# A change to a kernel

A Trainium2 kernel in Tile for eight cores. Each change is traced through the code before it is run; then its result is given, and at the end why.

## The inputs

From the reference program:

~~~python
kernel_name = 'mk_adaln_d1_jaxref_r8_c0fe92'
~~~

The reference program's inputs, by name, type and shape, before any split over the cores:

~~~text
L0_attn_hidden_states: bfloat16 [1, 2048, 512]
L0_attn_W_in: bfloat16 [2048, 512]
L0_attn_conv_w: bfloat16 [1024, 4]
L0_attn_conv_b: bfloat16 [1024]
L0_attn_Wx: bfloat16 [64, 1024]
L0_attn_dt_ln_w: bfloat16 [32]
L0_attn_b_ln_w: bfloat16 [16]
L0_attn_c_ln_w: bfloat16 [16]
L0_attn_Wdt: bfloat16 [1024, 32]
L0_attn_dt_bias: bfloat16 [1024]
L0_attn_A: bfloat16 [1024, 16]
L0_attn_D_param: bfloat16 [1024]
L0_attn_W_out: bfloat16 [512, 1024]
L0_ffn_W: bfloat16 [512, 512]
L0_ffn_b: bfloat16 [512]
L0_ffn_A: bfloat16 [512, 32]
L0_ffn_Bmat: bfloat16 [32, 512]
L0_ffn_LiMEs: bfloat16 [8, 32]
L0_c: bfloat16 [1, 512]
L0_wmod: bfloat16 [512, 3072]
~~~

## The kernel

This version passes the check below.

~~~python
from concourse import mybir
import concourse.bass as bass
from concourse.libnrt import CoreAddress
from concourse.replica_groups import get_dma_mask_from_physical, logical_to_physical_core_id
AF = mybir.ActivationFunctionType
OP = mybir.AluOpType
AX = mybir.AxisListType
ET = mybir.EngineType
BF = mybir.dt.bfloat16
F32 = mybir.dt.float32
H, D, N, R, L = 512, 1024, 16, 32, 2048
NCORE = 8
DC = D // NCORE
CHUNKS = [(0, 256), (256, 768), (1024, 1024)]
BLK = [256, 384, 512]
SHARD = ("core_a", "core_b", "hbm")
def input_shard_spec():
    return {
        "L0_attn_conv_w": (SHARD, None),
        "L0_attn_conv_b": (SHARD,),
        "L0_attn_Wx": (None, SHARD),
        "L0_attn_Wdt": (SHARD, None),
        "L0_attn_dt_bias": (SHARD,),
        "L0_attn_A": (SHARD, None),
        "L0_attn_D_param": (SHARD,),
        "L0_attn_W_out": (SHARD, None),
        "L0_ffn_W": (SHARD, None),
        "L0_ffn_b": (SHARD,),
        "L0_ffn_Bmat": (None, SHARD),
    }
def kernel(tc, ins, outs):
    nc = tc.nc
    G = [list(range(8))]
    x = ins["L0_attn_hidden_states"]
    out = outs[0]
    pid = nc.partition_id()
    from contextlib import ExitStack
    with ExitStack() as es:
        cp = es.enter_context(tc.sbuf_pool(name="const", bufs=1))
        wk = es.enter_context(tc.sbuf_pool(name="work", bufs=2))
        big = es.enter_context(tc.sbuf_pool(name="big", bufs=1))
        rg = es.enter_context(tc.sbuf_pool(name="ring", bufs=3))
        ps = es.enter_context(tc.psum_pool(name="ps", bufs=3))
        psw = es.enter_context(tc.psum_pool(name="psw", bufs=2))
        psx = es.enter_context(tc.psum_pool(name="psx", bufs=1))
        psy = es.enter_context(tc.psum_pool(name="psy", bufs=1))
        es.enter_context(tc.manual_schedule(engines={ET.PE, ET.Activation, ET.DVE, ET.Pool, ET.SP}))
        def row(ap1d):
            return ap1d.unsqueeze(0)
        def col(ap1d):
            return ap1d.unsqueeze(1)
        cpx = es.enter_context(tc.sbuf_pool(name="xch", bufs=1))
        moda = cpx.tile([128, 8, 2], F32, name="moda")
        hfall = big.tile([128, N * 514], BF, name="hfall", tag="hs")
        hf = []
        hf2 = big.tile([128, 4096], BF, name="hf2")
        for c, (base, T) in enumerate(CHUNKS):
            v = hf2[:] if c == 2 else hfall[:, base * 4:(base + T) * 4]
            hf.append(v.rearrange("p (r k a t) -> p r k a t", r=8, k=4, a=2))
        rps = [cpx.tile([64, 8, T // 8], BF, name=f"rp{c}") for c, (b_, T) in enumerate(CHUNKS)]
        bcd = [nc.dram_tensor(f"bcd{c}", [64, 2, 8, T // 16], BF) for c, (b_, T) in enumerate(CHUNKS)]
        dts = [cpx.tile([32, 2, 8, T // 16], BF, name=f"dt{c}") for c, (b_, T) in enumerate(CHUNKS)]
        plA = cpx.tile([128, 8, 512], BF, name="plA")
        plB = cpx.tile([128, 8, 424], BF, name="plB")
        yrs = [cpx.tile([128, 8, 128], BF, name=f"yr{g}") for g in range(2)]
        mr = cpx.tile([128, 8, 2], F32, name="mr")
        dsts = [[moda[:]], [hf[0]], [hf[1]], [hf[2]]]
        for c in range(3):
            dsts += [[rps[c][:]], [bcd[c][:, :, :, :], dts[c][:]]]
        dsts += [[plA[:]], [yrs[0][:]], [yrs[1][:]], [mr[:]], [plB[:]]]
        XMOD, XH, XA, XN, XW, XY, XM = 0, (1, 2, 3), (4, 6, 8), (5, 7, 9), (10, 14), (11, 12), 13
        cm = tc.collective(replica_groups=G, shared_outs=[d for l in dsts for d in l], sems=len(dsts))
        cc = cm.__enter__()
        def xsend(i, *sends):
            inc = 0
            for dst, src, kw in sends:
                inc += cc.remote_dma_broadcast_einops(dst, src, remote_sem=cc.sems[i], **kw)
            cc.wait_inc(cc.sems[i], inc, acquire=dsts[i])
        xt = [cp.tile([128, H], BF, name=f"xt{g}") for g in range(2)]
        own = [(0, 0), (0, 32), (1, 0)]
        for c, (base, T) in enumerate(CHUNKS):
            To = T // NCORE
            g, off = own[c]
            nc.sync.dma_start(out=xt[g][off:off + To, :], in_=x[0, bass.ds(pid * To + base, To), :])
        cT = cp.tile([128, 4], BF, name="cT")
        nc.scalar.dma_start(out=cT[:], in_=ins["L0_c"][0, :].rearrange("(k p) -> p k", p=128))
        wm = ins["L0_wmod"].rearrange("(k p) m -> p k m", p=128)
        wmc = cp.tile([128, 2, 4, 128], BF, name="wmc")
        for j in range(2):
            nc.scalar.dma_start(out=wmc[:, j, :, :], in_=wm[:, :, bass.ds(pid * 128 + 1536 * j, 128)])
        W_in = ins["L0_attn_W_in"]
        wnat = cp.tile([128, 2, H], BF, name="wnat")
        for j in range(2):
            nc.sync.dma_start(out=wnat[:, j, :], in_=W_in[bass.ds(pid * DC + D * j, DC), :])
        identf = cp.tile([128, 128], F32, name="identf")
        nc.gpsimd.memset(identf[:], 1.0)
        nc.gpsimd.affine_select(out=identf[:], in_=identf[:], compare_op=OP.is_equal, fill=0.0,
                                base=0, pattern=[[-1, 128]], channel_multiplier=1)
        ident = cp.tile([128, 128], BF, name="ident")
        nc.vector.tensor_copy(ident[:], identf[:])
        small = cp.tile([128, 4 + 1 + 1 + N], BF, name="small")
        nc.sync.dma_start(out=small[:, 0:4], in_=ins["L0_attn_conv_w"][:, :])
        nc.sync.dma_start(out=small[:, 4:5], in_=col(ins["L0_attn_conv_b"][:]))
        wx = cp.tile([64, DC], BF, name="wx")
        nc.sync.dma_start(out=wx[:], in_=ins["L0_attn_Wx"][:, :])
        nc.sync.dma_start(out=small[:, 5:6], in_=col(ins["L0_attn_D_param"][:]))
        nc.sync.dma_start(out=small[:, 6:6 + N], in_=ins["L0_attn_A"][:, :])
        wdt = cp.tile([128, R], BF, name="wdt")
        nc.sync.dma_start(out=wdt[:], in_=ins["L0_attn_Wdt"][:, :])
        dtb = cp.tile([1, DC], BF, name="dtb")
        nc.sync.dma_start(out=dtb[:], in_=row(ins["L0_attn_dt_bias"][:]))
        lnw = cp.tile([64, 1], BF, name="lnw")
        nc.gpsimd.dma_start(out=lnw[0:32, :], in_=col(ins["L0_attn_dt_ln_w"][:]))
        nc.gpsimd.dma_start(out=lnw[32:48, :], in_=col(ins["L0_attn_b_ln_w"][:]))
        nc.gpsimd.dma_start(out=lnw[48:64, :], in_=col(ins["L0_attn_c_ln_w"][:]))
        mhalf = cp.tile([128, 1], F32, name="mhalf")
        nc.gpsimd.memset(mhalf[:], -0.5)
        blk = cp.tile([64, 64], BF, name="blk")
        nc.gpsimd.memset(blk[:], 1.0 / 16)
        nc.gpsimd.memset(blk[0:32, 0:32], 1.0 / 32)
        nc.gpsimd.memset(blk[0:32, 32:64], 0.0)
        nc.gpsimd.memset(blk[32:64, 0:32], 0.0)
        nc.gpsimd.affine_select(out=blk[32:64, 32:48], in_=blk[32:64, 32:48], compare_op=OP.is_ge, fill=0.0,
                                base=15, pattern=[[0, 16]], channel_multiplier=-1)
        nc.gpsimd.affine_select(out=blk[32:64, 48:64], in_=blk[32:64, 48:64], compare_op=OP.is_ge, fill=0.0,
                                base=-16, pattern=[[0, 16]], channel_multiplier=1)
        def ln_stats(src):
            st = wk.tile([128, 6], F32, name="bnst")
            nc.vector.bn_stats(st[:], src[:])
            mv = wk.tile([128, 2], F32, name="bnmv")
            nc.vector.bn_aggr(mv[:], st[:])
            rs = wk.tile([128, 1], F32, name="bnrs")
            nc.vector.tensor_scalar(rs[:], mv[:, 1:2], 1e-5, None, OP.add)
            nc.gpsimd.tensor_tensor(rs[:], rs[:], mhalf[:, 0:1], OP.pow)
            return mv, rs
        def ln_apply(src, mv, rs, nb=1):
            xn = wk.tile([128, H], BF, name="xn")
            w = H // nb
            for b in range(nb):
                nc.vector.tensor_scalar(xn[:, b * w:(b + 1) * w], src[:, b * w:(b + 1) * w], mv[:, 0:1], rs[:],
                                        OP.subtract, OP.mult)
            return xn
        def transpose4(xn):
            p = ps.tile([128, 4, 128], BF, tag="m", name="ptr")
            for k in range(4):
                nc.tensor.transpose(p[:, k, :], xn[:, k * 128:(k + 1) * 128], ident[:])
            return p
        nc.scalar.preload_act_table_set("silu_and_others")
        ce = cp.tile([128, 4], F32, name="ce")
        nc.scalar.activation(ce[:], cT[:], AF.Silu)
        wo_n = cp.tile([64, D], BF, name="wo_n")
        wf_n = cp.tile([64, H], BF, name="wf_n")
        wmr = cp.tile([128, 4, 2, 64], BF, name="wmr")
        fa = cp.tile([128, 4, R], BF, name="fa")
        bro = cp.tile([1, 64], BF, name="bro")
        bmo = cp.tile([R, 64], BF, name="bmo")
        li = cp.tile([8, R], BF, name="li")
        nc.scalar.dma_start(out=wmr[:, :, 0, :], in_=wm[:, :, bass.ds(pid * 64 + 2 * H, 64)])
        nc.scalar.dma_start(out=wmr[:, :, 1, :], in_=wm[:, :, bass.ds(pid * 64 + 5 * H, 64)])
        nc.scalar.dma_start(out=wo_n[:], in_=ins["L0_attn_W_out"][:, :])
        nc.scalar.dma_start(out=wf_n[:], in_=ins["L0_ffn_W"][:, :])
        nc.scalar.dma_start(out=li[:], in_=ins["L0_ffn_LiMEs"][:, :])
        def tail_loads():
            nc.sync.dma_start(out=fa[:], in_=ins["L0_ffn_A"].rearrange("(k p) d -> p k d", p=128))
            nc.sync.dma_start(out=bro[:], in_=row(ins["L0_ffn_b"][:]))
            nc.sync.dma_start(out=bmo[:], in_=ins["L0_ffn_Bmat"][:, :])
        ones = cp.tile([128, 512], BF, name="ones")
        nc.vector.memset(ones[:], 1.0)
        eps6 = cp.tile([64, 1], F32, name="eps6")
        nc.vector.memset(eps6[:], 1e-6)
        eps5 = cp.tile([128, 1], F32, name="eps5")
        nc.vector.memset(eps5[:], 1e-5)
        upre = big.tile([128, 2, 2 + L // 2], BF, name="upre")
        nc.vector.memset(upre[:, :, 0:2], 0.0)
        S_tiles = [hfall[:, 4096:4096 + N * 130].rearrange("p (n t) -> p n t", n=N), big.tile([128, N, 386], BF, name="S1", tag="Sb")]
        nc.vector.memset(S_tiles[0][:, :, 0:1], 0.0)
        def hf_out(c, p):
            To = CHUNKS[c][1] // NCORE
            off = own[c][1]
            ho = wk.tile([128, 4, 2, To // 2], BF, name=f"ho{c}", bufs=1)
            nc.vector.tensor_copy(ho[:], p[:, :, off:off + To].rearrange("p k (t a) -> p k a t", a=2))
            return ho
        def hf_view(c, k):
            return hf[c][:, :, k, :, :].rearrange("p r a t -> p a r t")
        def h_send(c, ho):
            xsend(XH[c], (hf[c], ho[:], dict(repeat="R p k a t -> S p R k a t")))
        def warm(n):
            pwm = psw.tile([128, 512], F32, name="w")
            for i in range(n):
                nc.tensor.matmul(pwm[:], ident[:], ones[:], start=True, stop=True)
        warm(7)
        st0 = ln_stats(xt[0])
        scv = cp.tile([128, 4], BF, name="scv")
        nc.vector.tensor_copy(scv[:], ce[:])
        st1 = ln_stats(xt[1])
        pmod = ps.tile([128, 2], F32, tag="m", name="pmod")
        for j in range(2):
            for k in range(4):
                nc.tensor.matmul(pmod[:, j:j + 1], wmc[:, j, k, :], scv[:, k:k + 1], start=(k == 0), stop=(k == 3))
        mown = cp.tile([128, 2], F32, name="mown")
        nc.vector.tensor_copy(mown[:], pmod[:])
        xsend(XMOD, (moda[:], mown[:], dict(repeat="R p e -> S p R e")))
        warm(2)
        xn0 = ln_apply(xt[0], *st0)
        p0 = transpose4(xn0)
        ho0 = hf_out(0, p0)
        h_send(0, ho0)
        ho1 = hf_out(1, p0)
        h_send(1, ho1)
        wTr = cp.tile([128, 2, 4, 128], BF, name="wTr")
        def w_in(j, copy):
            p = ps.tile([128, 4, 128], BF, tag="m", name="ptr")
            for k in range(4):
                nc.tensor.transpose(p[:, k, :], wnat[:, j, k * 128:(k + 1) * 128], ident[:])
            copy(wTr[:, j, :, :], p[:])
        w_in(0, nc.scalar.copy)
        xn1 = ln_apply(xt[1], *st1)
        smf = cp.tile([128, 6 + N], F32, name="smf")
        nc.vector.tensor_copy(smf[:], small[:, 0:6 + N])
        ncb = cp.tile([128, 1], F32, name="ncb")
        nc.vector.tensor_scalar(ncb[:], small[:, 4:5], -1.0, None, OP.mult)
        ca1 = cp.tile([128, 4], F32, name="ca1")
        nc.vector.tensor_scalar(ca1[:], moda[:, 4:8, 0], 1.0, None, OP.add)
        wT = cp.tile([128, 2, 4, 128], BF, name="wT")
        for k in range(4):
            nc.vector.tensor_scalar(wT[:, 0, k, :], wTr[:, 0, k, :], ca1[:, k:k + 1], None, OP.mult)
        sab = cp.tile([128, 2, 4], BF, name="sab")
        nc.vector.tensor_copy(sab[:, 0, :], moda[:, 0:4, 0])
        nc.vector.tensor_tensor(sab[:, 1, :], moda[:, 0:4, 0], sab[:, 0, :], OP.subtract)
        bu = cp.tile([128, 2], F32, name="bu")
        def w_bias(j):
            pbu = ps.tile([128, 1], F32, tag="m", name="pbu")
            for i in range(8):
                nc.tensor.matmul(pbu[:], wTr[:, j, i % 4, :], sab[:, i // 4, i % 4:i % 4 + 1],
                                 start=(i == 0), stop=(i == 7))
            nc.vector.tensor_copy(bu[:, j:j + 1], pbu[:])
        p1 = transpose4(xn1)
        pwx = ps.tile([128, 64], BF, tag="m", name="ptr")
        nc.tensor.transpose(pwx[:], wx[:], ident[0:64, 0:64])
        wxT = cp.tile([128, 64], BF, name="wxT")
        nc.scalar.copy(wxT[:], pwx[:])
        ho2 = hf_out(2, p1)
        lnwf = cp.tile([64, 1], F32, name="lnwf")
        nc.vector.tensor_copy(lnwf[:], lnw[:])
        dconv = cp.tile([128, 4, 128], BF, name="dconv")
        for k in range(4):
            nc.gpsimd.tensor_scalar(dconv[:, k, :], identf[:], smf[:, k:k + 1], None, OP.mult)
        h_send(2, ho2)
        Af = smf[:, 6:6 + N]
        dD = cp.tile([128, 128], BF, name="dD")
        nc.gpsimd.tensor_scalar(dD[:], identf[:], smf[:, 5:6], None, OP.mult)
        wdtT = cp.tile([R, DC], BF, name="wdtT")
        us = [big.tile([128, 2, T // 2], BF, name=f"u{c}") for c, (b_, T) in enumerate(CHUNKS)]
        gs_ = [big.tile([128, T], BF, name=f"g{c}") for c, (b_, T) in enumerate(CHUNKS)]
        pps = [big.tile([64, T], BF, name=f"pp{c}", tag=("pp" if c < 1 else f"pp{c}")) for c, (b_, T) in enumerate(CHUNKS)]
        def inproj(c, j, b, pool=None):
            B = BLK[c]
            p = psx.tile([128, B], F32, name="x") if pool is psx else ps.tile([128, B], F32, tag="m", name="pu")
            for k in range(4):
                v = hf_view(c, k)
                if c:
                    v = v[:, b, :, :]
                nc.tensor.matmul(p[:], wT[:, j, k, :], v, start=(k == 0), stop=(k == 3))
            return p
        def u_evict(c, b, p, eng="act"):
            base, T = CHUNKS[c]
            Tp, pb = T // 2, base // 2
            if c == 0:
                dst, src = upre[:, :, 2:2 + Tp], p[:].rearrange("p (a t) -> p a t", a=2)
            else:
                dst, src = upre[:, b, 2 + pb:2 + pb + Tp], p[:]
            if eng == "act":
                nc.scalar.activation(dst, src, AF.Identity, bias=bu[:, 0:1])
            else:
                nc.vector.tensor_scalar(dst, src, bu[:, 0:1], None, OP.add)
        def conv(c, a, pool=None):
            base, T = CHUNKS[c]
            Tp = T // 2
            q = 2 + base // 2
            E, O = upre[:, 0, :], upre[:, 1, :]
            taps = [[(0, O, -2), (1, E, -1), (2, O, -1), (3, E, 0)],
                    [(0, E, -1), (1, O, -1), (2, E, 0), (3, O, 0)]]
            p = psx.tile([128, Tp], F32, name="x") if pool is psx else ps.tile([128, Tp], F32, tag="m", name="pc")
            for i, (k, s, d) in enumerate(taps[a]):
                nc.tensor.matmul(p[:], dconv[:, k, :], s[:, q + d:q + d + Tp], start=(i == 0), stop=(i == 3))
            return p
        def u_silu(c, a, p):
            nc.scalar.activation(us[c][:, a, :], p[:], AF.Silu, bias=smf[:, 4:5])
        ues = {}
        def u_exp(c, a, p):
            ues[a] = wk.tile([128, CHUNKS[c][1] // 2], F32, name="ue", tag="t2k", bufs=3)
            nc.scalar.activation(ues[a][:], p[:], AF.Exp, scale=-1.0, bias=ncb[:])
            nc.vector.tensor_scalar(ues[a][:], ues[a][:], 1e19, None, OP.min)
        def u_ln(a):
            nc.scalar.activation(ues[a][:], ues[a][:], AF.Ln, bias=1.0)
        def u_sig(a):
            nc.scalar.activation(ues[a][:], ues[a][:], AF.Exp, scale=-1.0)
        def u_fin(c, a, p):
            nc.vector.scalar_tensor_tensor(out=us[c][:, a, :], in0=p[:], scalar=smf[:, 4:5], in1=ues[a][:],
                                           op0=OP.add, op1=OP.mult)
        def g_silu(c, b, p):
            B = BLK[c]
            nc.scalar.activation(gs_[c][:, b * B:(b + 1) * B], p[:], AF.Silu, bias=bu[:, 1:2])
        def ssm_mm(c):
            T, B = CHUNKS[c][1], BLK[c]
            uf = us[c][:].rearrange("p a t -> p (a t)")
            pl_ = []
            for b in range(T // B):
                p = ps.tile([64, B], F32, tag="m", name="pss")
                nc.tensor.matmul(p[:], wxT[:], uf[:, b * B:(b + 1) * B], start=True, stop=True)
                pl_.append(p)
            return pl_
        def ssm_copy(c, pl_, eng):
            B = BLK[c]
            for b, p in enumerate(pl_):
                if eng == "act":
                    nc.scalar.copy(pps[c][:, b * B:(b + 1) * B], p[:])
                else:
                    nc.vector.tensor_copy(pps[c][:, b * B:(b + 1) * B], p[:])
        def ssm_partial(c, eng):
            ssm_copy(c, ssm_mm(c), eng)
        def a2a_send(c):
            xsend(XA[c], (rps[c][:].rearrange("p r (a t) -> p r a t", a=2),
                          pps[c][:].rearrange("p (a s t) -> p a s t", a=2, s=8),
                          dict(rearrange="R p a S t -> S p R a t")))
        praws, sqs, pmss, rss, nrms = {}, {}, {}, {}, {}
        def ssm_sum(c):
            To = CHUNKS[c][1] // 8
            praws[c] = ps.tile([64, To], F32, tag="m", name="praw")
            for r in range(8):
                nc.tensor.matmul(praws[c][:], ident[0:64, 0:64], rps[c][:, r, :], start=(r == 0), stop=(r == 7))
        def ssm_raw(c):
            To = CHUNKS[c][1] // 8
            raw = wk.tile([64, To], F32, name=f"raw{c}", bufs=1)
            nc.vector.tensor_copy(raw[:], praws[c][:])
            praws[c] = raw
        def ssm_sq(c):
            sqs[c] = wk.tile([64, CHUNKS[c][1] // 8], BF, name=f"sq{c}", bufs=1)
            nc.scalar.activation(sqs[c][:], praws[c][:], AF.Square)
        def ssm_ms(c):
            To = CHUNKS[c][1] // 8
            pmss[c] = ps.tile([64, To], F32, tag="m", name="pms")
            nc.tensor.matmul(pmss[c][:], blk[:], sqs[c][:], start=True, stop=True)
        def ssm_rs(c):
            rss[c] = wk.tile([64, CHUNKS[c][1] // 8], F32, name=f"rs{c}", bufs=1)
            nc.scalar.activation(rss[c][:], pmss[c][:], AF.Ln, bias=eps6[:])
            nc.scalar.activation(rss[c][:], rss[c][:], AF.Exp, scale=-0.5)
        def ssm_nrm(c):
            nrms[c] = wk.tile([64, CHUNKS[c][1] // 8], BF, name=f"nrm{c}", bufs=1)
            nc.vector.scalar_tensor_tensor(out=nrms[c][:], in0=praws[c][:], scalar=lnwf[:], in1=rss[c][:],
                                           op0=OP.mult, op1=OP.mult)
        def ag_send(c):
            nv = nrms[c][:].rearrange("p (a t) -> p a t", a=2)
            kw = dict(repeat="R p a t -> S p a R t")
            xsend(XN[c], (bcd[c][:, :, :, :], nv, kw), (dts[c][:], nv[0:32], kw))
        deltas, dus, dss = {}, {}, {}
        def alloc_delta(c):
            T = CHUNKS[c][1]
            deltas[c] = big.tile([128, T], F32, name="delta", bufs=2)
            dus[c] = big.tile([128, T], BF, name="du", bufs=2)
            dss[c] = big.tile([128, T // 2], F32, name="dsum", bufs=2)
        zp_ = {}
        def dt_proj(c, b):
            B = BLK[c]
            dtf = dts[c][:].rearrange("p a r t -> p (a r t)")
            p = ps.tile([128, B], F32, tag="m", name="pz")
            nc.tensor.matmul(p[:], dtb[:], ones[0:1, 0:B], start=True, stop=False)
            nc.tensor.matmul(p[:], wdtT[:], dtf[:, b * B:(b + 1) * B], start=False, stop=True)
            zp_[c, b] = [p, None]
        def softplus(c, *blocks):
            for b in blocks:
                zp_[c, b][1] = wk.tile([128, BLK[c]], F32, name="spt", tag="t2k", bufs=3)
                nc.scalar.activation(zp_[c, b][1][:], zp_[c, b][0][:], AF.Abs)
            for b in blocks:
                t = zp_[c, b][1]
                nc.scalar.activation(t[:], t[:], AF.Exp, scale=-1.0)
            for b in blocks:
                t = zp_[c, b][1]
                nc.scalar.activation(t[:], t[:], AF.Ln, bias=1.0)
        def mk_delta(c, b):
            p, t = zp_[c, b]
            sl = slice(b * BLK[c], (b + 1) * BLK[c])
            nc.vector.scalar_tensor_tensor(out=deltas[c][:, sl], in0=p[:], scalar=0.0, in1=t[:],
                                           op0=OP.max, op1=OP.add)
        def mk_du(c, b, eng):
            sl = slice(b * BLK[c], (b + 1) * BLK[c])
            eng.tensor_tensor(dus[c][:, sl], deltas[c][:, sl], us[c][:].rearrange("p a t -> p (a t)")[:, sl], OP.mult)
        def mk_ds(c):
            T = CHUNKS[c][1]
            nc.gpsimd.tensor_tensor(dss[c][:], deltas[c][:, 0:T // 2], deltas[c][:, T // 2:T], OP.add)
        steps = []
        for c, (base, T) in enumerate(CHUNKS):
            w = 1024 // T
            for n in range(0, N, w):
                steps.append((c, n, w))
        NS = len(steps)
        first = [0, 4, 20]
        bt_, ct_, aeos, Ps, bs, ws, qs, qcs, scs = {}, {}, {}, {}, {}, {}, {}, {}, {}
        btct = {}
        def load_row(s, r0, nm, bufs):
            c, n, w = steps[s]
            T = CHUNKS[c][1]
            t = rg.tile([128, w, T], BF, name=nm, bufs=bufs)
            nc.sync.dma_start(out=t[:], in_=bass.AP(bcd[c], (r0 + n) * T, [[0, 128], [T, w], [1, T]]))
            return t
        def A_b(s):
            bt_[s] = load_row(s, 32, "Bt", 4)
        def A_c(s):
            ct_[s] = load_row(s, 48, "Ct", 6)
        def A_bc(c):
            T = CHUNKS[c][1]
            bt = wk.tile([16, T // 2], BF, name="bt16", bufs=1)
            ct = wk.tile([16, T // 2], BF, name="ct16", bufs=1)
            nc.sync.dma_start(out=bt[:], in_=bass.AP(bcd[c], 32 * T, [[T, 16], [1, T // 2]]))
            nc.sync.dma_start(out=ct[:], in_=bass.AP(bcd[c], 48 * T, [[T, 16], [1, T // 2]]))
            btct[c] = (bt, ct)
        def B_exp(s):
            c, n, w = steps[s]
            T = CHUNKS[c][1]
            aeos[s] = rg.tile([128, w, T], BF, name="aeo", bufs=5)
            Ps[s] = rg.tile([128, w, T // 2], F32, name="P", bufs=4)
            for i in range(w):
                nc.scalar.activation(aeos[s][:, i, :], deltas[c][:], AF.Exp, scale=Af[:, n + i:n + i + 1])
            for i in range(w):
                nc.scalar.activation(Ps[s][:, i, :], dss[c][:], AF.Exp, scale=Af[:, n + i:n + i + 1])
        def C_b(s):
            c, n, w = steps[s]
            T = CHUNKS[c][1]
            bs[s] = rg.tile([128, w, T], BF, name="b", bufs=3)
            nc.vector.tensor_tensor(bs[s][:], dus[c][:].unsqueeze(1).to_broadcast([128, w, T]), bt_[s][:],
                                    OP.mult)
        def C_w(s):
            c, n, w = steps[s]
            T = CHUNKS[c][1]
            Tp = T // 2
            w2 = rg.tile([128, w, Tp], BF, name="w2", bufs=2)
            nc.vector.tensor_tensor(w2[:], aeos[s][:, :, Tp:T], bs[s][:, :, 0:Tp], OP.mult)
            ws[s] = psw.tile([128, w, Tp], F32, name="w")
            nc.tensor.matmul(ws[s][:], ident[:], bs[s][:, :, Tp:T], start=True, stop=False)
            nc.tensor.matmul(ws[s][:], ident[:], w2[:], start=False, stop=True)
        Sc = {}
        def D_scan(s):
            c, n, w = steps[s]
            Tp = CHUNKS[c][1] // 2
            if s in first:
                if c < 2:
                    Sc[c] = S_tiles[c]
                else:
                    Sc[c] = big.tile([128, N, 514], BF, name="S2", tag="hs")
                if c:
                    ppT = CHUNKS[c - 1][1] // 2
                    nc.vector.tensor_copy(Sc[c][:, :, 0:1], Sc[c - 1][:, :, ppT:ppT + 1])
            S = Sc[c]
            for i in range(w):
                nc.vector.tensor_tensor_scan(S[:, n + i, 1:Tp + 1], Ps[s][:, i, :], ws[s][:, i, :], S[:, n + i, 0:1],
                                             OP.mult, OP.add)
        def E_q(s):
            c, n, w = steps[s]
            Tp = CHUNKS[c][1] // 2
            qs[s] = rg.tile([128, w, Tp], BF, name="q", bufs=4)
            nc.vector.tensor_tensor(qs[s][:], aeos[s][:, :, 0:Tp], Sc[c][:, n:n + w, 0:Tp], OP.mult)
        def F_sc(s, eng):
            c, n, w = steps[s]
            T = CHUNKS[c][1]
            Tp = T // 2
            scs[s] = rg.tile([128, w, Tp], BF, name="sc", bufs=4)
            eng.tensor_tensor(scs[s][:], Sc[c][:, n:n + w, 1:Tp + 1], ct_[s][:, :, Tp:T], OP.mult)
        def F_qc(s, eng):
            c, n, w = steps[s]
            Tp = CHUNKS[c][1] // 2
            qcs[s] = rg.tile([128, w, Tp], BF, name="qc", bufs=4)
            eng.tensor_tensor(qcs[s][:], qs[s][:], ct_[s][:, :, 0:Tp], OP.mult)
        ys = {}
        dcbs = {}
        def cb_pre(c):
            Tp = CHUNKS[c][1] // 2
            bt, ct = btct[c]
            cb = wk.tile([16, Tp], BF, name="cb16", bufs=1)
            nc.vector.tensor_tensor(cb[:], bt[:], ct[:], OP.mult)
            pcb = ps.tile([128, Tp], F32, tag="m", name="pcb")
            nc.tensor.matmul(pcb[:], ones[0:16, 0:128], cb[:], start=True, stop=True)
            dcbs[c] = pcb
        def cb_post(c):
            Tp = CHUNKS[c][1] // 2
            dcb = wk.tile([128, Tp], BF, name="dcb", bufs=1)
            nc.vector.tensor_tensor(dcb[:], dcbs[c][:], dus[c][:, 0:Tp], OP.mult)
            dcbs[c] = dcb
        def y_init(c):
            Tp = CHUNKS[c][1] // 2
            ys[c] = [psy.tile([128, Tp], F32, name=f"y{a}") for a in range(2)]
            for a in range(2):
                nc.tensor.matmul(ys[c][a][:], dD[:], us[c][:, a, :], start=True, stop=False)
            nc.tensor.matmul(ys[c][0][:], ident[:], dcbs[c][:], start=False, stop=False)
        def G_y(s):
            c, n, w = steps[s]
            for a, t in ((1, scs[s]), (0, qcs[s])):
                for i in range(w):
                    nc.tensor.matmul(ys[c][a][:], ident[:], t[:, i, :], start=False, stop=(n + i == N - 1))
        y2 = [big.tile([128, 1024], BF, name=f"y2_{g}", tag=f"y2_{g}") for g in range(2)]
        def y_out(c):
            base, T = CHUNKS[c]
            Tp = T // 2
            g, o = (0, base) if c < 2 else (1, 0)
            for a in ((0, 1) if c < 2 else (1, 0)):
                nc.vector.tensor_tensor(y2[g][:, o:o + T].rearrange("p (t a) -> p a t", a=2)[:, a, :], ys[c][a][:],
                                        gs_[c][:, a * Tp:(a + 1) * Tp], OP.mult)
        tw = {}
        pl = cp.tile([128, 936], BF, name="pl")
        nc.gpsimd.memset(pl[:, 800:936], 0.0)
        wk_bm = cp.tile([R, 64], F32, name="bmh")
        def w_gate1(h):
            if h == 0:
                tw["slo"] = cp.tile([128, 4], F32, name="slo")
                nc.vector.tensor_tensor(tw["slo"][:], ce[:], scv[:], OP.subtract)
                tw["srep"] = wk.tile([128, 8, 128], BF, name="srep", tag="t2k", bufs=3)
            v = (ce, tw["slo"])[h]
            for k in range(4):
                nc.vector.tensor_scalar(tw["srep"][:, 4 * h + k, :], ones[:, 0:128], v[:, k:k + 1], None, OP.mult)
        def w_gate2():
            p = psw.tile([128, 2, 64], F32, tag="w", name="pg")
            for k in range(8):
                nc.tensor.matmul(p[:], tw["srep"][:, k, :], wmr[:, k % 4, :, :], start=(k == 0), stop=(k == 7))
            tw["pg"] = p
        def w_gate3():
            p = tw["pg"]
            pgs = wk.tile([128, 2, 64], F32, name="pgs", bufs=1)
            nc.vector.tensor_copy(pgs[:], p[:])
            sg = wk.tile([128, 2, 64], F32, name="gsg", bufs=1)
            nc.vector.tensor_scalar(sg[:], pgs[:], 0.0, 2.0, OP.is_ge, OP.mult)
            mag = wk.tile([128, 2, 64], F32, name="gmag", bufs=1)
            nc.vector.scalar_tensor_tensor(out=mag[:], in0=pgs[:], scalar=-1.0, in1=pgs[:], op0=OP.mult, op1=OP.max)
            nc.vector.tensor_scalar(mag[:], mag[:], 0.25, None, OP.max)
            go = wk.tile([128, 2, 64], F32, name="go", bufs=1)
            nc.vector.scalar_tensor_tensor(out=go[:], in0=sg[:], scalar=-1.0, in1=mag[:], op0=OP.add, op1=OP.mult)
            tw["go"] = go
            tw["cb"] = cp.tile([128, 4], F32, name="cb1")
            nc.vector.tensor_scalar(tw["cb"][:], moda[:, 4:8, 1], 1.0, None, OP.add)
        def w_trans1():
            p = psw.tile([128, 8, 64], BF, tag="w", name="ptr")
            for k in range(8):
                nc.tensor.transpose(p[:, k, :], wo_n[:, k * 128:(k + 1) * 128], ident[0:64, 0:64])
            tw["p1"] = p
        def w_evict1():
            nc.vector.tensor_tensor(pl[:, 0:512].rearrange("p (k o) -> p k o", k=8), tw["p1"][:],
                                    tw["go"][:, 0:1, :].to_broadcast([128, 8, 64]), OP.mult)
        def w_trans2():
            p = psx.tile([128, 5, 64], BF, tag="x", name="ptr")
            for k in range(4):
                nc.tensor.transpose(p[:, k, :], wf_n[:, k * 128:(k + 1) * 128], ident[0:64, 0:64])
            nc.tensor.transpose(p[0:R, 4, 0:8], li[:], ident[0:8, 0:8])
            tw["p2"] = p
        def w_evict2():
            go, p = tw["go"], tw["p2"]
            nc.vector.tensor_tensor(pl[:, 512:768].rearrange("p (k o) -> p k o", k=4), p[:, 0:4, :],
                                    go[:, 1:2, :].to_broadcast([128, 4, 64]), OP.mult)
            nc.vector.tensor_copy(pl[:, 768:800].rearrange("p (k o) -> p k o", k=4), p[:, 0:4, 0:8])
            tw["liT"] = cp.tile([R, 8], BF, name="liT")
            nc.vector.tensor_copy(tw["liT"][:], p[0:R, 4, 0:8])
        def w_evict3():
            go = tw["go"]
            nc.gpsimd.tensor_tensor(pl[0:1, 800:864], bro[:], go[0:1, 1, :], OP.mult)
            nc.gpsimd.tensor_scalar(wk_bm[:], bmo[:], 0.5, None, OP.mult)
            nc.gpsimd.tensor_tensor(pl[0:R, 864:928], wk_bm[:], go[0:R, 1, :], OP.mult)
            nc.gpsimd.tensor_copy(pl[0:1, 928:936], bro[:, 0:8])
        def w_send(i):
            if i == 0:
                xsend(XW[0], (plA[:], pl[:, 0:512], dict(repeat="R p f -> S p R f")))
            else:
                xsend(XW[1], (plB[:], pl[:, 512:936], dict(repeat="R p f -> S p R f")))
        woT = plA[:].rearrange("p r (k o) -> p k r o", k=8)
        wfT = plB[:, :, 0:256].rearrange("p r (k o) -> p k r o", k=4)
        wf8 = plB[:, 0, 256:288].rearrange("p (k o) -> p k o", k=4)
        brow = plB[0:1, :, 288:352]
        bms = plB[0:R, :, 352:416]
        brow8 = plB[0:1, 0, 416:424]
        x1s = [cp.tile([128, H], F32, name=f"x1_{g}") for g in range(2)]
        zts = [cp.tile([R, 128], BF, name=f"zt_{g}") for g in range(2)]
        mx = cp.tile([128, 2], F32, name="mx")
        hsl = cp.tile([128, 16], F32, name="hsl")
        tt = [{}, {}]
        def t_send(g):
            kw = dict(rearrange="R p S t -> S p R t")
            if g == 0:
                xsend(XY[0], (yrs[0][:, :, 0:32], y2[0][:, 0:256].rearrange("p (s t) -> p s t", s=8), kw),
                      (yrs[0][:, :, 32:128], y2[0][:, 256:1024].rearrange("p (s t) -> p s t", s=8), kw))
            else:
                xsend(XY[1], (yrs[1][:], y2[1][:].rearrange("p (s t) -> p s t", s=8), kw))
        def t_oproj(g, lo, hi):
            if lo == 0:
                tt[g]["X"] = (psx if g == 0 else psw).tile([128, 512], F32, name=("x" if g == 0 else "w"))
                nc.tensor.matmul(tt[g]["X"][:], ident[:], xt[g][:], start=True, stop=False)
            for r in range(lo, hi):
                nc.tensor.matmul(tt[g]["X"][:], yrs[g][:, r, :], woT[:, r, :, :], start=False, stop=(r == 7))
        def t_ln1(g):
            X = tt[g]["X"]
            st = wk.tile([128, 6], F32, name="bnst")
            nc.vector.bn_stats(st[:], X[:])
            mv = wk.tile([128, 2], F32, name="bnmv")
            nc.vector.bn_aggr(mv[:], st[:])
            rs = wk.tile([128, 1], F32, name="bnrs")
            nc.scalar.activation(rs[:], mv[:, 1:2], AF.Ln, bias=eps5[:])
            nc.scalar.activation(rs[:], rs[:], AF.Exp, scale=-0.5)
            tt[g]["st"] = (mv, rs)
        def t_ln2(g):
            xn = ln_apply(tt[g]["X"], *tt[g]["st"], nb=2)
            pt = []
            for h in range(2):
                p = ps.tile([128, 2, 128], BF, tag="m", name="ptr")
                for k in range(2):
                    nc.tensor.transpose(p[:, k, :], xn[:, (2 * h + k) * 128:(2 * h + k + 1) * 128], ident[:])
                pt += [p[:, 0, :], p[:, 1, :]]
            tt[g]["pt"] = pt
        def t_mod(g):
            pt = tt[g]["pt"]
            hT = [wk.tile([128, 128], BF, name=f"hT{g}_{k}", bufs=1) for k in range(4)]
            for k in range(4):
                if g == 0 or k < 2:
                    nc.scalar.activation(hT[k][:], pt[k], AF.Identity, scale=tw["cb"][:, k:k + 1],
                                         bias=moda[:, k, 1:2])
                else:
                    nc.vector.tensor_scalar(hT[k][:], pt[k], tw["cb"][:, k:k + 1], moda[:, k, 1:2],
                                            OP.mult, OP.add)
            tt[g]["hT"] = hT
            nc.scalar.copy(x1s[g][:], tt[g]["X"][:])
        def t_z(g):
            hT = tt[g]["hT"]
            pz = ps.tile([R, 128], F32, tag="m", name="pzt")
            for k in range(4):
                nc.tensor.matmul(pz[:], fa[:, k, :], hT[k][:], start=(k == 0), stop=(k == 3))
            pa = ps.tile([64, 16], F32, tag="m", name="pa")
            for k in range(4):
                nc.tensor.matmul(pa[:, 0:8], hT[k][:].rearrange("p (t a) -> p a t", a=2)[:, 1, :],
                                 wf8[:, k, :], start=(k == 0), stop=False)
            nc.tensor.matmul(pa[:, 0:8], ones[0:1, 0:64], brow8, start=False, stop=True)
            tt[g]["pa"] = pa
            nc.scalar.copy(zts[g][:], pz[:])
        def t_anchor(g):
            pa = tt[g]["pa"]
            nc.tensor.matmul(pa[:, 8:16], zts[g][:].rearrange("p (t a) -> p a t", a=2)[:, 1, :], tw["liT"][:],
                             start=True, stop=True)
            nc.vector.tensor_reduce(mx[64 * g:64 * g + 64, :], pa[:].rearrange("p (s e) -> p s e", s=2), axis=AX.X,
                                    op=OP.max, apply_absolute_value=True)
            nc.vector.tensor_copy(hsl[64 * g:64 * g + 64, :], pa[:])
        def t_h(g, lo=0, hi=5):
            hT = tt[g]["hT"]
            if lo == 0:
                tt[g]["F"] = (psx if g == 0 else psw).tile([128, 512], F32, name=("x" if g == 0 else "w"))
            for k in range(lo, min(hi, 4)):
                nc.tensor.matmul(tt[g]["F"][:], hT[k][:], wfT[:, k, :, :], start=(k == 0), stop=False)
            if hi == 5:
                nc.tensor.matmul(tt[g]["F"][:], ones[0:1, 0:128], brow, start=False, stop=False)
        p = inproj(0, 0, 0)
        w_bias(0)
        u_evict(0, 0, p)
        w_in(1, nc.vector.tensor_copy)
        for k in range(4):
            nc.vector.tensor_scalar(wT[:, 1, k, :], wTr[:, 1, k, :], ca1[:, k:k + 1], None, OP.mult)
        pc = [conv(0, a) for a in range(2)]
        for a in range(2):
            u_silu(0, a, pc[a])
        w_bias(1)
        p = inproj(0, 1, 0, psx)
        g_silu(0, 0, p)
        nc.scalar.preload_act_table_set("natural_log_exp_and_others")
        w_gate1(0)
        ssm_partial(0, "dve")
        a2a_send(0)
        w_gate1(1)
        for b in range(2):
            u_evict(1, b, inproj(1, 0, b), "dve")
        ssm_sum(0)
        ssm_sq(0)
        ssm_ms(0)
        ssm_rs(0)
        ssm_nrm(0)
        ag_send(0)
        pc = [conv(1, a, (psx, None)[a]) for a in range(2)]
        for a in range(2):
            u_exp(1, a, pc[a])
        pwd = ps.tile([R, DC], BF, tag="m", name="ptr")
        nc.tensor.transpose(pwd[:], wdt[:], ident[:])
        nc.vector.tensor_copy(wdtT[:], pwd[:])
        w_gate2()
        for a in range(2):
            u_ln(a)
        w_trans1()
        w_gate3()
        A_b(0)
        A_c(0)
        A_b(1)
        A_bc(0)
        for s in range(1, 4):
            A_c(s)
            if s < 3:
                A_b(s + 1)
        tail_loads()
        alloc_delta(0)
        dt_proj(0, 0)
        softplus(0, 0)
        for a in range(2):
            u_sig(a)
        w_evict1()
        pu2 = [inproj(2, 0, 0)]
        mk_delta(0, 0)
        mk_ds(0)
        mk_du(0, 0, nc.vector)
        B_exp(0)
        C_b(0)
        for a in range(2):
            u_fin(1, a, pc[a])
        p = ssm_mm(1)
        C_w(0)
        ssm_copy(1, p, "dve")
        a2a_send(1)
        C_b(1)
        B_exp(1)
        B_exp(2)
        bg = {s: [] for s in range(NS + 3)}
        def at(s, f, *a):
            bg[s].append(lambda: f(*a))
        held = {}
        def hold(key, f, *a):
            held[key] = f(*a)
        at(0, ssm_sum, 1)
        at(0, ssm_sq, 1)
        at(0, ssm_ms, 1)
        at(0, ssm_rs, 1)
        def norm1():
            ssm_nrm(1)
            ag_send(1)
            for f, i in ((A_b, 4), (A_bc, 1), (A_c, 4), (A_b, 5)):
                f(i)
        def delta1():
            for b in range(2):
                mk_delta(1, b)
            mk_ds(1)
            for b in range(2):
                mk_du(1, b, nc.vector)
        at(1, norm1)
        at(3, delta1)
        at(1, alloc_delta, 1)
        for b in range(2):
            at(1, dt_proj, 1, b)
        at(1, softplus, 1, 0, 1)
        at(0, lambda: u_evict(2, 0, pu2[0], "dve"))
        at(0, lambda: pu2.append(inproj(2, 0, 1)))
        at(1, lambda: u_evict(2, 1, pu2[1], "dve"))
        for a in range(2):
            at(4, lambda a=a: hold(("c", a), conv, 2, a))
        for b in range(2):
            at(5, lambda b=b: hold(("g", b), inproj, 1, 1, b, (psx, ps)[b]))
        def visit():
            nc.scalar.preload_act_table_set("silu_and_others")
            for a in range(2):
                u_silu(2, a, held["c", a])
            for b in range(2):
                g_silu(1, b, held["g", b])
            nc.scalar.preload_act_table_set("natural_log_exp_and_others")
        at(6, visit)
        at(7, ssm_partial, 2, "act")
        at(8, a2a_send, 2)
        at(10, ssm_sum, 2)
        at(10, ssm_sq, 2)
        at(10, ssm_ms, 2)
        at(11, ssm_rs, 2)
        at(12, ssm_nrm, 2)
        at(12, ag_send, 2)
        at(15, alloc_delta, 2)
        for b in range(2):
            at(15, dt_proj, 2, b)
            at(15 + b, softplus, 2, b)
            at(16 + b, mk_delta, 2, b)
        at(17, mk_ds, 2)
        for b in range(2):
            at(17, mk_du, 2, b, (nc.vector, nc.gpsimd)[b])
        at(8, w_trans2)
        at(9, w_evict2)
        at(10, w_evict3)
        at(9, w_send, 0)
        at(18, w_send, 1)
        def last_gates():
            nc.scalar.preload_act_table_set("silu_and_others")
            for b in range(2):
                g_silu(2, b, inproj(2, 1, b))
            nc.scalar.preload_act_table_set("natural_log_exp_and_others")
        at(33, last_gates)
        for c in range(3):
            s0 = first[c]
            at(s0, cb_pre, c)
            at(s0 + 1, cb_post, c)
            if c:
                at(s0 + 2, y_out, c - 1)
            at(s0 + 2, y_init, c)
        at(23, t_send, 0)
        at(25, t_oproj, 0, 0, 4)
        at(26, t_oproj, 0, 4, 8)
        at(27, t_ln1, 0)
        at(28, t_ln2, 0)
        at(29, t_mod, 0)
        at(30, t_z, 0)
        at(31, t_anchor, 0)
        at(31, t_h, 0)
        for s in range(NS):
            if 2 <= s < NS - 4:
                A_b(s + 4)
            if 2 <= s < NS - 3:
                A_c(s + 3)
            if s and s + 4 in first:
                A_bc(steps[s + 4][0])
            D_scan(s)
            if s == NS - 1:
                F_sc(s, nc.gpsimd)
                E_q(s)
                F_qc(s, nc.vector)
                E_q(s - 1)
                F_qc(s - 1, nc.vector)
                G_y(s - 2)
                break
            if s == 0:
                C_w(1)
            if s == 3:
                E_q(s)
            for f in bg[s]:
                f()
            for i in {1: [], 2: [], 3: [4, 5, 6]}.get(s, [s + 3]):
                if i < NS:
                    B_exp(i)
            if s == 3:
                C_b(4)
                C_w(4)
                C_b(5)
                C_w(5)
            else:
                if s != 2 and s < NS - 2:
                    C_b(s + 2)
                if s < NS - 2:
                    E_q(s)
                if s != 2 and s < NS - 2:
                    C_w(s + 2)
            F_sc(s, nc.gpsimd)
            if s < NS - 2:
                F_qc(s, nc.gpsimd)
            if s >= 2:
                G_y(s - 2)
        G_y(NS - 2)
        G_y(NS - 1)
        y_out(2)
        t_send(1)
        warm(4)
        t_oproj(1, 0, 8)
        t_ln1(1)
        t_ln2(1)
        t_mod(1)
        t_z(1)
        t_anchor(1)
        xsend(XM, (mr[:], mx[:], dict(repeat="R p e -> S p R e")))
        cm.__exit__(None, None, None)
        of = big.tile([128, 2, 8, H], BF, name="of", tag="hs")
        co = tc.collective(replica_groups=G, shared_outs=[of[:]], sems=4)
        cc2 = co.__enter__()
        onesf = cp.tile([2, 128], F32, name="onesf")
        nc.gpsimd.memset(onesf[:], 1.0)
        t_h(1, 0, 2)
        gm = wk.tile([128, 2], F32, name="gm")
        nc.vector.tensor_reduce(gm[:], mr[:].rearrange("p r e -> p e r"), axis=AX.X, op=OP.max)
        pm = ps.tile([2, 128], F32, tag="m", name="pm")
        nc.tensor.transpose(pm[:], gm[:], identf[:])
        t_h(1, 2, 4)
        m1 = wk.tile([2, 1], F32, name="m1")
        nc.vector.tensor_reduce(m1[:], pm[:], axis=AX.X, op=OP.max)
        md = wk.tile([2, 2], F32, name="md")
        nc.vector.tensor_scalar(md[:], identf[0:2, 0:2], m1[:], None, OP.mult)
        pb = ps.tile([128, 2], F32, tag="m", name="pb")
        nc.tensor.matmul(pb[:], onesf[:], md[:], start=True, stop=True)
        t_h(1, 4, 5)
        warm(6)
        ng = wk.tile([128, 2], F32, name="ng")
        nc.vector.tensor_scalar(ng[:], pb[:], 1e-6, -2.0, OP.max, OP.mult)
        nc.vector.reciprocal(ng[:], ng[:])
        lg = wk.tile([128, 8], F32, name="lg")
        nc.vector.tensor_scalar(lg[:], hsl[:, 0:8], ng[:, 0:1], None, OP.mult)
        nc.vector.scalar_tensor_tensor(out=lg[:], in0=hsl[:, 8:16], scalar=ng[:, 1:2], in1=lg[:],
                                       op0=OP.mult, op1=OP.add)
        nmx = wk.tile([128, 1], F32, name="nmx")
        nc.vector.tensor_reduce(nmx[:], lg[:], axis=AX.X, op=OP.min)
        pe = wk.tile([128, 8], F32, name="pe")
        se = wk.tile([128, 1], F32, name="se")
        nc.scalar.activation(pe[:], lg[:], AF.Exp, bias=nmx[:], scale=-1.0, accum_out=se[:])
        srt = wk.tile([128, 8], F32, name="srt")
        nc.vector.max(srt[:], pe[:])
        rse = wk.tile([128, 1], F32, name="rse")
        nc.vector.reciprocal(rse[:], se[:])
        pd_ = wk.tile([128, 8], F32, name="pd_")
        nc.vector.tensor_scalar(pd_[:], pe[:], srt[:, 1:2], rse[:], OP.subtract, OP.mult)
        mk = wk.tile([128, 8], F32, name="mk")
        nc.scalar.activation(mk[:], pd_[:], AF.Exp, scale=-2.0)
        nc.vector.tensor_scalar(mk[:], mk[:], 1.0, None, OP.add)
        nc.vector.reciprocal(mk[:], mk[:])
        sw = wk.tile([128, 1], F32, name="sw")
        nc.vector.scalar_tensor_tensor(out=pe[:], in0=pe[:], scalar=1.0, in1=mk[:], op0=OP.mult, op1=OP.mult,
                                       accum_out=sw[:])
        nc.vector.scalar_tensor_tensor(out=sw[:], in0=se[:], scalar=1e-9, in1=sw[:], op0=OP.mult, op1=OP.add)
        nc.vector.reciprocal(sw[:], sw[:])
        wt = wk.tile([128, 8], BF, name="wt")
        nc.vector.tensor_scalar(wt[:], pe[:], sw[:], None, OP.mult)
        pw = ps.tile([8, 128], BF, tag="m", name="pw")
        nc.tensor.transpose(pw[:], wt[:], ident[:])
        wT8 = wk.tile([8, 128], BF, name="wT8")
        nc.vector.tensor_copy(wT8[:], pw[:])
        pmx = ps.tile([R, 128], F32, tag="m", name="pmx")
        nc.tensor.matmul(pmx[:], li[:], wT8[:], start=True, stop=True)
        ob = [wk.tile([128, H], BF, name=f"ob{g}", bufs=1) for g in range(2)]
        zps = []
        for g in range(2):
            zp = wk.tile([R, 64, 2], BF, name=f"zp{g}", bufs=1)
            nc.vector.tensor_tensor(zp[:], zts[g][:].rearrange("p (t a) -> p t a", a=2),
                                    pmx[:, 64 * g:64 * g + 64].unsqueeze(2).to_broadcast([R, 64, 2]), OP.mult)
            nc.tensor.matmul(tt[g]["F"][:], zp[:].rearrange("p t a -> p (t a)"), bms, start=False, stop=True)
        for g in range(2):
            nc.vector.tensor_tensor(ob[g][:], tt[g]["F"][:], x1s[g][:], OP.add)
        def store(g, ranks, src):
            for c, (base, T) in enumerate(CHUNKS):
                To = T // NCORE
                gc, off = own[c]
                if gc != g:
                    continue
                dst = out[0, base:base + T, :].rearrange("(r t) h -> t r h", r=8)
                eng = nc.sync if off == 0 else nc.scalar
                eng.dma_start(out=dst[:, ranks[0]:ranks[1], :], in_=src[off:off + To])
        for arm in tc.SwitchCoreId([ET.Pool, ET.SP, ET.Activation]):
            rank = arm.logical % 8
            phys = [logical_to_physical_core_id(arm.logical - rank + r, arm.node_id_4) for r in range(8)]
            if rank:
                to = CoreAddress.from_physical(phys[0])
                for g in range(2):
                    cc2.remote_dma(of[:, g, rank, :], ob[g][:], remote_sem=cc2.sems[2 * g + rank // 4], pid=to.pnc,
                                   routing_id=to.rid, dma_engine_mask=get_dma_mask_from_physical(phys[rank], phys[0]))
            else:
                cc2.wait_entry_barrier(synchronizes=[of[:]])
                for g in range(2):
                    store(g, (0, 1), ob[g][:].unsqueeze(1))
                for g, (lo, hi) in ((0, (1, 4)), (1, (1, 4)), (0, (4, 8)), (1, (4, 8))):
                    n = sum(get_dma_mask_from_physical(phys[r], phys[0]).bit_count() for r in range(lo, hi))
                    cc2.wait_inc(cc2.sems[2 * g + lo // 4], n, acquire=[of[:, g, lo:hi, :]])
                    store(g, (lo, hi), of[:, g, lo:hi, :])
        co.__exit__(None, None, None)
~~~

## The check

Each version is built for the chip and then run in the instruction-level simulator with its race detector on. The run must end, and the outputs must be finite and agree with the reference within bounds. A version can fail by a data race, a semaphore race, a deadlock, NaN or inf, wrong values, a read of memory that it has not written, or a refusal by the build. The simulator fills memory that was never written with NaN and refuses most reads of bytes that still belong to an earlier tile. Tile gives a tile its slot at its first write; tiles of one tag take their slots in the order in which the code first writes them, while other ready work may be reordered; a deadlock over slots is found when the kernel is built.

## Change 1, to the kernel above

~~~diff
--- before.py
+++ after.py
@@ -423,11 +423,11 @@
                 nc.scalar.activation(aeos[s][:, i, :], deltas[c][:], AF.Exp, scale=Af[:, n + i:n + i + 1])
             for i in range(w):
                 nc.scalar.activation(Ps[s][:, i, :], dss[c][:], AF.Exp, scale=Af[:, n + i:n + i + 1])
-        def C_b(s):
+        def C_b(s, eng=nc.vector):
             c, n, w = steps[s]
             T = CHUNKS[c][1]
             bs[s] = rg.tile([128, w, T], BF, name="b", bufs=3)
-            nc.vector.tensor_tensor(bs[s][:], dus[c][:].unsqueeze(1).to_broadcast([128, w, T]), bt_[s][:],
+            eng.tensor_tensor(bs[s][:], dus[c][:].unsqueeze(1).to_broadcast([128, w, T]), bt_[s][:],
                                     OP.mult)
         def C_w(s):
             c, n, w = steps[s]
@@ -700,19 +700,18 @@
         for a in range(2):
             u_sig(a)
         w_evict1()
-        pu2 = [inproj(2, 0, 0)]
         mk_delta(0, 0)
         mk_ds(0)
         mk_du(0, 0, nc.vector)
         B_exp(0)
         C_b(0)
+        C_b(1, nc.gpsimd)
         for a in range(2):
             u_fin(1, a, pc[a])
         p = ssm_mm(1)
         C_w(0)
         ssm_copy(1, p, "dve")
         a2a_send(1)
-        C_b(1)
         B_exp(1)
         B_exp(2)
         bg = {s: [] for s in range(NS + 3)}
@@ -736,19 +735,18 @@
             mk_ds(1)
             for b in range(2):
                 mk_du(1, b, nc.vector)
-        at(1, norm1)
         at(3, delta1)
         at(1, alloc_delta, 1)
         for b in range(2):
             at(1, dt_proj, 1, b)
         at(1, softplus, 1, 0, 1)
-        at(0, lambda: u_evict(2, 0, pu2[0], "dve"))
-        at(0, lambda: pu2.append(inproj(2, 0, 1)))
-        at(1, lambda: u_evict(2, 1, pu2[1], "dve"))
+        for b in range(2):
+            at(2 + b, lambda b=b: hold(("u", b), inproj, 2, 0, b))
+            at(4, lambda b=b: u_evict(2, b, held["u", b]))
         for a in range(2):
-            at(4, lambda a=a: hold(("c", a), conv, 2, a))
+            at(5, lambda a=a: hold(("c", a), conv, 2, a))
         for b in range(2):
-            at(5, lambda b=b: hold(("g", b), inproj, 1, 1, b, (psx, ps)[b]))
+            at(6, lambda b=b: hold(("g", b), inproj, 1, 1, b, (psx, ps)[b]))
         def visit():
             nc.scalar.preload_act_table_set("silu_and_others")
             for a in range(2):
@@ -756,8 +754,8 @@
             for b in range(2):
                 g_silu(1, b, held["g", b])
             nc.scalar.preload_act_table_set("natural_log_exp_and_others")
-        at(6, visit)
-        at(7, ssm_partial, 2, "act")
+        at(7, visit)
+        at(8, ssm_partial, 2, "act")
         at(8, a2a_send, 2)
         at(10, ssm_sum, 2)
         at(10, ssm_sq, 2)
@@ -765,9 +763,9 @@
         at(11, ssm_rs, 2)
         at(12, ssm_nrm, 2)
         at(12, ag_send, 2)
-        at(15, alloc_delta, 2)
+        at(14, alloc_delta, 2)
         for b in range(2):
-            at(15, dt_proj, 2, b)
+            at(14, dt_proj, 2, b)
             at(15 + b, softplus, 2, b)
             at(16 + b, mk_delta, 2, b)
         at(17, mk_ds, 2)
@@ -786,7 +784,7 @@
         at(33, last_gates)
         for c in range(3):
             s0 = first[c]
-            at(s0, cb_pre, c)
+            bg[s0].insert(0, lambda c=c: cb_pre(c))
             at(s0 + 1, cb_post, c)
             if c:
                 at(s0 + 2, y_out, c - 1)
@@ -835,6 +833,8 @@
                     C_b(s + 2)
                 if s < NS - 2:
                     E_q(s)
+                if s == 1:
+                    norm1()
                 if s != 2 and s < NS - 2:
                     C_w(s + 2)
             F_sc(s, nc.gpsimd)
~~~

### Trace

1. Hunks in order.
 - `C_b` gains `eng=nc.vector`; it touches ring `b` (3 bufs), `dus` and `bt_`.
 - In the prelude `pu2 = [inproj(2, 0, 0)]` goes (one `ps` tag `m` tile), and `C_b(1)` moves before `u_fin`, on `nc.gpsimd`.
 - `at(1, norm1)` goes.
 - The `pu2` entries become `held["u", b]` at trips 2 and 3, evicted at trip 4. `conv(2, a)` moves from 4 to 5 and `inproj(1, 1, b, ...)` from 5 to 6.
 - `visit` moves from 6 to 7, and `ssm_partial(2)` from 7 to 8.
 - `alloc_delta(2)` and `dt_proj(2, b)` move from 15 to 14.
 - `cb_pre(c)` goes to the front of `bg[0]`, `bg[4]`, `bg[20]`.
 - In the loop, `if s == 1: norm1()` is placed after `E_q(s)` and before `C_w(s + 2)`.

2. Is `C_b(1, nc.gpsimd)` legal and ordered? Its operands are `bs[1]`, `dus[0]` and `bt_[1]`, all BF tiles in SBUF. The Trainium skill forbids GpSimd only PSUM among these memories. `mk_du(0, 0, nc.vector)` writes `dus[0]` first and `A_b(1)` loads `bt_[1]` first. Ring `b` then holds bs[0] and bs[1] of three. Its consumer, `C_w(1)`, comes at trip 0. Both dependencies cross engines on tracked tiles, so Tile supplies the semaphores. Closed.

3. Does the prelude still fit tag `m`, three slots? Live tiles are pc[1] (from `conv(1, 1, None)`), `pwd` (evicted into `wdtT`), and pz(0,0) (consumed by `mk_delta(0, 0)`). `ssm_mm(1)` needs two slots: `pwd` is free and pz(0,0) is freed on DVE before `u_fin`. `ssm_copy(1, p, "dve")` drains both. PE meets `ssm_mm(1)` before the `C_w(0)` matmuls, and DVE runs `u_fin` before w2, so no cycle appears.

4. Trip 0. `bg[0]` is now `cb_pre(0)`, `ssm_sum(1)`, `ssm_sq(1)`, `ssm_ms(1)`, `ssm_rs(1)`. Tag `m` receives pcb(0), praw(1) and pms(1), which is exactly three. pms is released by the Ln in `ssm_rs`. praw stays until `ssm_nrm(1)`, and pcb until `cb_post(0)` at trip 1. `A_bc(0)` preceded `cb_pre(0)`, so its inputs are loaded.

5. Trip 1, slots first. After `D_scan(1)`, `bg[1]` runs `alloc_delta(1)`, `dt_proj(1, 0)`, `dt_proj(1, 1)`, `softplus(1, 0, 1)`, `cb_post(0)`. pz(1,0) takes the pms slot. pz(1,1) finds pcb, praw and pz(1,0) occupied. Is that a deadlock? `cb_post(0)` runs on DVE after `D_scan(1)`, whose `ws[1]` came from `C_w(1)` at trip 0. Neither depends on pz(1,1), so pcb is released and PE continues. No slot cycle closes here.

6. Trip 1, data. `dt_proj(1, b)` contains `nc.tensor.matmul(p[:], wdtT[:], dtf[:, b * B:(b + 1) * B], start=False, stop=True)`, with `dtf` a view of `dts[1]`. Who writes `dts[1]`? Only `ag_send(1)`, through `xsend(XN[c], (bcd[c][:, :, :, :], nv, kw), (dts[c][:], nv[0:32], kw))`, and the ordering for a reader is `cc.wait_inc(cc.sems[i], inc, acquire=dsts[i])` inside that same `xsend`. `ag_send(1)` is called only in `norm1`. In the old list `at(1, norm1)` was registered before the `dt_proj` entries, so the acquire preceded the reads.

7. Where does `norm1` now stand? The loop executes `for f in bg[s]: f()` first, then `B_exp`, then the else branch with `C_b(3)`, `E_q(1)`, and only then `norm1()`. The entries `at(1, dt_proj, 1, b)` and `at(1, softplus, 1, 0, 1)` were not moved. So both projections are written before any send into or wait on `dts[1]`. Engines PE, ACT, DVE, Pool and SP are under `manual_schedule`, so the PE stream keeps the read in its written place among PE's own instructions.

8. Could the bytes nevertheless have arrived? `dts[1]` is its own tile in pool `xch`, bufs=1, with no memset and no other use. The local core's share needs `ssm_nrm(1)`, which needs the Exp in `ssm_rs(1)`, then DVE work, then a DMA; the skill's DMA page gives about 2 µs fixed cost. pz(1,0) needs only its slot, freed by the Ln before that Exp. No printed dependency holds its second matmul for any core's data. Thus it reads 32 partitions of `dts[1]` not yet written, NaN in the simulator. The later remote writes are also unordered with that PE read, as peers do not wait for it; that is a secondary race.

9. What would the NaN touch? pz(1,b) feeds `softplus` and `mk_delta(1, b)`, hence `deltas[1]`, the scan state and the outputs. Nothing masks it. The read itself comes before those consequences.

10. Remaining places. Trip 2 puts pu(0) in the praw slot freed by `ssm_nrm(1)`. Trip 3 runs `delta1` first, freeing the pz slots for pu(1). Trip 4 adds pcb(1), making three, then both `u_evict`. Trip 5 takes two conv tiles beside pcb(1), and `cb_post(1)` frees the latter. Trip 6 has one `psx` tile and one `m` tile. `visit` at 7 drains them before `w_trans2` uses `psx` at 8. `ssm_partial(2)` precedes `a2a_send(2)` in `bg[8]`, since it was registered first. These hold.

11. `dt_proj(2, b)` at 14 follows `ag_send(2)` at 12. `alloc_delta(2)` reuses chunk 0's buffers, whose last readers were `B_exp(3)`, `C_b(3)` and `cb_post(0)`. `A_bc(1)` and `A_b(4)` inside `norm1` still follow the `bcd[1]` acquire and precede `cb_pre(1)` and `C_b(4)`. These close as well.

12. Weighing. No slot deadlock or illegal operand was found. The certain fault is `dt_proj(1, b)` reading `dts[1]` before `norm1` sends and acquires it. The forecast is a read of never-written memory; the race on the same bytes and NaN downstream rank after it, though either could be the form in which the tool first reports it.

Verdict before the run: it reads memory that it has not written, or goes out of bounds (chance of passing: 3 in 100).

### Result

The version read memory that it had not written, or went out of bounds.

~~~text
concourse.bass_interp.WorkerFailure: Worker process crashed during simulation: 1 (exit code 1), 3 (exit code 1), 4 (exit code 1), 5 (exit code 1), 7 (exit code 1), 8 (exit code 1)
Worker 1 raised RuntimeError: Attempt to read data for sbuf tensor dt1_137 (id: 13) accessed memory that's uninitialized
(The other workers' errors are in this exception's `raised`, and on stderr.)
~~~

## Trying a fix

Steps 6 to 8 found this fault. The tensor `dt1_137` that worker 1 reads uninitialized is `dts[1]`, read by `dt_proj(1, b)` in `bg[1]` before `norm1()` sends and acquires it. The projections and `softplus` must follow `norm1()`, so trip 2 keeps its new place.

~~~diff
--- before.py
+++ after.py
@@ -739,6 +739,6 @@
         at(1, alloc_delta, 1)
         for b in range(2):
-            at(1, dt_proj, 1, b)
-        at(1, softplus, 1, 0, 1)
+            at(2, dt_proj, 1, b)
+        at(2, softplus, 1, 0, 1)
         for b in range(2):
             at(2 + b, lambda b=b: hold(("u", b), inproj, 2, 0, b))
~~~

At trip 2 both projections follow the acquire of `dts[1]`, and `delta1` still finds their results at trip 3. Tag `m` then holds two pz tiles and pu(0), exactly its three slots, after `cb_post(0)` and `ssm_nrm(1)` released theirs. `delta1` frees two before pu(1). No `B_exp` of chunk 1 comes before trip 3. The remaining risk is a fault in the other moved entries that the NaN read hid. Chance of passing: 88 in 100.

The patched version passed the check.

The run confirms that the unwritten read is gone. The patched version was not run on a chip. The patch cures the fault: both projections are now written after the acquire. It gives up only their place, and that of `softplus`, in trip 1. "so trip 2 keeps its new place" should say that `norm1()` keeps its place. Directly after `norm1()` was another place for them, untested. The other moved entries passed together, none tested alone.

## Why change 1 failed

The settled rule is that `cc.wait_inc` by default holds no engine: it makes this core's later reads and writes of the `acquire=` buffers wait for the count, so a read written before it is not held. In the original kernel `at(1, norm1)` was registered before the projections and protected them.

A chip could be harmed too (not run): by the code nothing orders the read after the data, so it could take stale bytes into `deltas[1]`.

The trace in hindsight. The forecast before the run of change 1 was right; steps 6 and 7 decided it. A slip in step 7: "then `B_exp`". In trip 1 `{1: [], 2: [], 3: [4, 5, 6]}` gives an empty list, so no `B_exp` runs; the order found there is unaffected. Another in step 8: pz(1,0) does not need "only its slot", since the matmuls of `C_w(2)`, written in trip 0 after `bg[0]`, stand before it on PE and wait for `w2` from DVE; `ssm_nrm(1)` is written later still on DVE, so the conclusion holds. The form that the printed message reports, out of those that step 12 left open, is the unwritten read. The race in step 8, peers' writes against the early PE read, is not in that message, which gives worker 1's error alone; the patched version lacks it, since there the read follows the acquire.

To carry over. When a send that contains a `wait_inc` with `acquire=` is moved, check that every reader of the data that it brings is still written after it, including deferred calls left in a list that runs earlier.
